# A change to a kernel

A Trainium2 kernel in raw Bass. Each change is traced through the code before it is run; then its result is given, and at the end why.

## The inputs

The reference program's inputs, by name, type and shape:

~~~text
L0_attn_x: float32 [16, 256, 128]
L0_attn_w_qkv: float32 [128, 384]
L0_attn_b_qkv: float32 [384]
L0_attn_w_fc: float32 [128, 128]
L0_attn_b_fc: float32 [128]
L0_ffn_gate_w: float32 [64, 128]
L0_ffn_gate_bias: float32 [64]
L0_ffn_Wg: float32 [64, 88, 128]
L0_ffn_Wu: float32 [64, 88, 128]
L0_ffn_Wd: float32 [64, 128, 88]
L0_ffn_Sg: float32 [176, 128]
L0_ffn_Su: float32 [176, 128]
L0_ffn_Sd: float32 [128, 176]
L0_c: float32 [16, 128]
L0_wmod: float32 [128, 768]
L1_attn_Wq: float32 [128, 128]
L1_attn_Wk: float32 [128, 128]
L1_attn_Wv: float32 [128, 128]
L1_attn_Wb: float32 [128, 16]
L1_attn_Wo: float32 [128, 128]
L1_attn_bo: float32 [128]
L1_ffn_router_w: float32 [128, 9]
L1_ffn_router_b: float32 [9]
L1_ffn_w1: float32 [8, 128, 512]
L1_ffn_w2: float32 [8, 512, 128]
L1_c: float32 [16, 128]
L1_wmod: float32 [128, 768]
~~~

## The kernel

This version passes the check below. Parts that the changes do not touch are left out, as marked.

~~~python
from contextlib import ExitStack
import numpy as np
import concourse.bass as bass
from concourse import mybir
F32 = mybir.dt.float32
BF16 = mybir.dt.bfloat16
F32R = mybir.dt.float32r
ALU = mybir.AluOpType
ACT = mybir.ActivationFunctionType
AX = mybir.AxisListType
P = 128
D = 128
BATCH, SEQ = 16, 256
TOK = BATCH * SEQ
TILES = TOK // P
HEADS, DEPTH = 16, 8
LN_EPS = 1e-5
BANK = 512
def ds(start, size):
    return bass.ds(start, size)
PARTS = 3
PAIRS = PARTS * PARTS
ROWS = PAIRS * DEPTH
ROWS_M = ROWS + PARTS
HALF = HEADS // 2
GROUP = 4
GROUPS = HEADS // GROUP
BUFS = 3
STACK_DMAS = PARTS * PARTS + PARTS
VW = 32
def attention(nc, T, x_fm, x_tm, mod):
    ident = T["ident"]
    w_qk, w_v, w_fc, bq_col, bk_col, bv_col = (T[k] for k in ("w_qk", "w_v", "w_fc", "bq_col", "bk_col", "bv_col"))
    ca1, sa, ga, ga_bfc = mod
    rstd, nmean = T["rstd"], T["mean"]
    with ExitStack() as ctx:
        def sb(name, shape, dt=F32):
            return ctx.enter_context(nc.sbuf_tensor(name, shape, dt))
        def sem(name):
            return ctx.enter_context(nc.semaphore(name))
        xn = sb("at_xn", [P, 2, D])
        hb = sb("at_h", [P, BUFS, SEQ])
        qk = sb("at_qk", [P, 2 * SEQ])
        rest = sb("at_rest", [P, 2 * SEQ])
        rest2 = sb("at_rest2", [P, 2 * SEQ])
        part = sb("at_part", [P, PARTS, 2 * SEQ], BF16)
        qs = sb("at_qs", [P, BUFS, HEADS, SEQ], BF16)
        ks = sb("at_ks", [P, BUFS, HEADS, SEQ], BF16)
        v1 = sb("at_v", [P, BUFS, 2, HEADS, VW])
        negm = sb("at_negm", [P, BUFS, 2, HALF, 2])
        nrow = sb("at_nrow", [HALF, SEQ])
        nrest = sb("at_nrest", [HALF, SEQ])
        nrest2 = sb("at_nrest2", [HALF, SEQ])
        nzero = sb("at_nzero", [HALF, SEQ])
        npart = sb("at_npart", [HALF, PARTS, SEQ], BF16)
        pt = sb("at_p", [P, 2 * GROUP, 2, SEQ])
        osb = sb("at_o", [P, GROUPS, SEQ])
        rden = sb("at_rden", [P, 2, HEADS])
        a_tm = sb("at_a", [P, 2, HEADS, DEPTH])
        a_fm = sb("at_afm", [P, SEQ])
        upd = sb("at_upd", [P, SEQ])
        bounce = nc.dram_tensor("qk_parts", [BUFS, 2, PARTS, DEPTH, HEADS, SEQ], BF16, kind="Internal").ap()
        nbounce = nc.dram_tensor("max_parts", [BUFS, 2, PARTS, HALF, SEQ], BF16, kind="Internal").ap()
        ps = T["psum"]
        P1, P2, OB, M0, M1 = [0, 1], [2, 3], (4, 5), 6, 7
        o_ps = ps[:, 4:6, :].rearrange("p a c -> p (a c)")
        filled = sem("at_filled")
        zero_filled = sem("at_zero_filled")
        xn_ready = sem("at_xn_ready")
        xt_done = sem("at_xt_done")
        h_ready = sem("at_h_ready")
        qk_proj = sem("at_qk_proj")
        qk_ready = sem("at_qk_ready")
        part_ready = sem("at_part_ready")
        rest_ready = sem("at_rest_ready")
        part_out = sem("at_part_out")
        stacked = sem("at_stacked")
        p1_done = sem("at_p1_done")
        max_done = sem("at_max_done")
        nrow_ready = sem("at_nrow_ready")
        nsplit = sem("at_nsplit")
        nrows_out = sem("at_nrows_out")
        nrows_in = [sem(f"at_nrows_in{i}") for i in range(2)]
        vn_done = sem("at_vn_done")
        v_ready = sem("at_v_ready")
        p2_done = sem("at_p2_done")
        exp_done = sem("at_exp_done")
        pv_done = sem("at_pv_done")
        o_ready = sem("at_o_ready")
        ot_done = sem("at_ot_done")
        rden_ready = sem("at_rden_ready")
        a_ready = sem("at_a_ready")
        at_done = sem("at_at_done")
        afm_ready = sem("at_afm_ready")
        fc_done = sem("at_fc_done")
        upd_ready = sem("at_upd_ready")
        x_added = sem("at_x_added")
        block = ctx.enter_context(nc.Block())
        def live(k):
            return {
# ... lines 101 to 106 stand in the diff
            with eng.Fori(0, (BATCH - 4) // BUFS) as i:
                for k in range(BUFS):
                    iteration(BUFS * i + 2 + k, 2 + k)
            for n in range(BATCH - 2, BATCH + 2):
                iteration(n, n)
        @block.tensor
        def _(pe):
            def transpose_negm(n, k, half, bank):
                pe.wait_ge(max_done, HEADS * n + HALF * (half + 1))
# ... lines 116 to 124 stand in the diff
                        if k > 0 or h >= 2:
                            pe.wait_ge(max_done, HEADS * n + h - 1)
                        for tt in range(2):
                            mm = pe.matmul(ps[:, P1[h % 2], tt * SEQ:(tt + 1) * SEQ],
                                           qs[0:ROWS, k % BUFS, h, tt * P:(tt + 1) * P], ks[0:ROWS, k % BUFS, h, :],
                                           start=True, stop=True)
                        mm.then_inc(p1_done, 1)
                    if f["p2"]:
                        m, j = n - 1, k - 1
                        if h % HALF == 0:
                            pe.wait_ge(nrows_in[h // HALF], 16 * (m + 1))
                        if j > 0 or h >= 2:
                            pe.wait_ge(exp_done, HEADS * m + h - 1)
                        for st in range(2):
                            mm = pe.matmul(ps[:, P2[h % 2], st * SEQ:(st + 1) * SEQ],
                                           ks[0:ROWS_M, j % BUFS, h, st * P:(st + 1) * P], qs[0:ROWS_M, j % BUFS, h, :],
                                           start=True, stop=True)
                        mm.then_inc(p2_done, 1)
            def pv(m, j, g):
                pe.wait_ge(exp_done, HEADS * m + GROUP * (g + 1))
                if g == 0:
                    pe.wait_ge(v_ready, m + 1)
                    if j > 0:
                        pe.wait_ge(o_ready, m)
                for st in range(2):
                    for c in range(GROUP):
                        h = GROUP * g + c
                        mm = pe.matmul(o_ps[VW * c:VW * (c + 1), g * SEQ:(g + 1) * SEQ],
                                       v1[:, j % BUFS, st, h, :], pt[:, h % (2 * GROUP), st, :],
                                       start=(st == 0), stop=(st == 1), tile_position=(0, VW * c))
                mm.then_inc(pv_done, 1)
            def iteration(n, k):
                f = live(k)
                if f["proj"]:
                    pe.wait_ge(h_ready, n + 2)
                    if live(k - 1)["p1"]:
                        pe.wait_ge(nrow_ready, 2 * n - 1)
                    for c in range(2):
# ... lines 163 to 171 stand in the diff
                            pe.wait_ge(upd_ready, n - 2)
                        for st in range(2):
                            mm = pe.matmul(ps[:, M1, st * P:(st + 1) * P], hb[:, k % BUFS, st * P:(st + 1) * P], w_v[:],
                                           start=True, stop=True)
                    if f["p2"]:
                        if not f["p1"]:
# ... lines 178 to 183 stand in the diff
                        pe.wait_ge(a_ready, n - 2)
                        pe.wait_ge(upd_ready, n - 2)
                    if f["proj"]:
                        pe.wait_ge(qk_ready, n + 2)
                    if f["p1"] or f["p2"]:
                        pe.wait_ge(v_ready, n + 1)
                        pe.wait_ge(nrow_ready, 2 * n)
                    for tt in range(2):
                        for g in range(GROUPS):
                            mm = pe.transpose(ps[:, M0 + tt, g * P:(g + 1) * P], osb[:, g, tt * P:(tt + 1) * P], ident[:])
                    mm.then_inc(ot_done, 1)
# ... lines 195 to 200 stand in the diff
                    elif f["proj"] and k >= -1:
                        pe.wait_ge(qk_ready, n + 2)
                    if f["xn"]:
                        pe.wait_ge(xn_ready, n + 3)
                        for tt in range(2):
                            mm = pe.transpose(ps[:, M0, tt * P:(tt + 1) * P], xn[:, tt, :], ident[:])
# ... lines 207 to 213 stand in the diff
                    pe.wait_ge(a_ready, n - 1)
                    for tt in range(2):
                        mm = pe.transpose(ps[:, M1, tt * P:(tt + 1) * P],
                                          a_tm[:, tt, :, :].rearrange("p h d -> p (h d)"), ident[:])
                    mm.then_inc(at_done, 1)
                scores(n, k, 3)
                if f["p2"]:
                    pv(n - 1, k - 1, 2)
                if f["tail"]:
                    pe.wait_ge(afm_ready, n - 1)
                    pe.matmul(ps[:, M1, 0:SEQ], w_fc[:], a_fm[:], start=True, stop=True).then_inc(fc_done, 1)
            run(pe, iteration)
        @block.vector
        def _(dve):
            def maxima(n, k, g):
                if not live(k)["p1"]:
                    return
                for h in range(GROUP * g, GROUP * (g + 1)):
                    dve.wait_ge(p1_done, HEADS * n + h + 1)
                    if h == 0 and k >= 2:
                        dve.wait_ge(vn_done, n)
                    nc.vector.tensor_reduce(negm[:, k % BUFS, h // HALF, h % HALF, :],
                                            ps[:, P1[h % 2], :].rearrange("p (t s) -> p t s", t=2),
                                            AX.X, ALU.max, negate=True).then_inc(max_done, 1)
            def iteration(n, k):
                f = live(k)
                if f["xn"]:
                    if k >= -1:
                        dve.wait_ge(xt_done, n + 2)
                    for tt in range(2):
                        t = 2 * n + 4 + tt
                        ins = nc.vector.tensor_scalar(xn[:, tt, :], x_tm[:, ds(t * D, D)], nmean[:, ds(t, 1)], rstd[:, ds(t, 1)],
                                                      ALU.subtract, ALU.mult)
                    ins.then_inc(xn_ready, 1)
                if f["proj"]:
                    dve.wait_ge(qk_proj, n + 2)
                    if k >= 0:
                        dve.wait_ge(part_ready, PARTS * (n + 1))
                    nc.vector.tensor_scalar(qk[:, 0:SEQ], ps[:, M0, 0:SEQ], bq_col[:, 0:1], None, ALU.add)
                    nc.vector.tensor_scalar(qk[:, SEQ:2 * SEQ], ps[:, M0, SEQ:2 * SEQ], bk_col[:, 0:1], None, ALU.add)\
                        .then_inc(qk_ready, 1)
                maxima(n, k, 0)
                if f["proj"]:
                    dve.wait_ge(part_ready, PARTS * (n + 1) + 1)
                    nc.vector.tensor_tensor(rest[:], qk[:], part[:, 0, :], ALU.subtract).then_inc(rest_ready, 1)
                maxima(n, k, 1)
                if f["proj"]:
                    dve.wait_ge(part_ready, PARTS * (n + 1) + 2)
                    nc.vector.tensor_tensor(rest2[:], rest[:], part[:, 1, :], ALU.subtract).then_inc(rest_ready, 1)
                if f["tail"]:
                    dve.wait_ge(ot_done, n - 1)
                    ov = ps[:, 6:8, :].rearrange("p t (h c) -> p (t h) c", c=VW)
                    nc.vector.reciprocal(rden[:].rearrange("p t h -> p (t h)"), ov[:, :, DEPTH]).then_inc(rden_ready, 1)
                    dve.wait_ge(rden_ready, n - 1)
                    if k >= 3:
                        dve.wait_ge(at_done, n - 2)
                    nc.vector.tensor_tensor(a_tm[:].rearrange("p t h d -> p (t h) d"), ov[:, :, 0:DEPTH],
                                            rden[:].rearrange("p t h -> p (t h)").unsqueeze(2).broadcast_to([P, 2 * HEADS, DEPTH]),
                                            ALU.mult).then_inc(a_ready, 1)
                maxima(n, k, 2)
                maxima(n, k, 3)
            nc.vector.memset(v1[:], 0.0).then_inc(filled, 1)
            nc.vector.memset(ks[64:ROWS_M, :, :, :], 1.0).then_inc(filled, 1)
            dve.wait_ge(filled, 2)
            nc.vector.memset(v1[:, :, :, :, DEPTH], 1.0).then_inc(filled, 1)
# ... lines 279 to 286 stand in the diff
                    nc.scalar.activation(pt[:, h % (2 * GROUP), :, :].rearrange("p s t -> p (s t)"), ps[:, P2[h % 2], :],
                                         ACT.Exp, scale=float(1.0 / np.sqrt(np.float32(DEPTH)))).then_inc(exp_done, 1)
            def cut(n, k, i):
                if i == 0:
                    act.wait_ge(qk_ready, n + 2)
                    if k >= 0:
                        act.wait_ge(part_out, 32 * (n + 1))
                else:
                    act.wait_ge(rest_ready, 2 * (n + 1) + i)
                nc.scalar.activation(part[:, i, :], (qk, rest, rest2)[i][:], ACT.Copy).then_inc(part_ready, 1)
            def iteration(n, k):
                f = live(k)
# ... lines 299 to 310 stand in the diff
                    if k >= 2:
                        act.wait_ge(pv_done, GROUPS * (n - 1))
                    nc.scalar.activation(v1[:, k % BUFS, :, :, 0:DEPTH],
                                         ps[:, M1, 0:SEQ].rearrange("p (s h d) -> p s h d", s=2, d=DEPTH), ACT.Copy)\
                        .then_inc(v_ready, 1)
                if f["p2"]:
                    if not f["p1"]:
# ... lines 318 to 329 stand in the diff
                        b = n + 2
                        nc.scalar.activation(hb[:, (k + 2) % BUFS, :], ps[:, M0, 0:SEQ], ACT.Identity, bias=sa[:, ds(b, 1)],
                                             scale=ca1[:, ds(b, 1)]).then_inc(h_ready, 1)
                    if f["p1"]:
                        if k > 0:
# ... lines 335 to 341 stand in the diff
                        act.wait_ge(fc_done, n - 2)
                    nc.scalar.activation(a_fm[:], ps[:, M1, 0:SEQ], ACT.Identity, bias=bv_col[:, 0:1]).then_inc(afm_ready, 1)
                if f["p2"]:
                    exps(n - 1, k - 1, 3)
                if f["tail"]:
                    b = n - 2
                    act.wait_ge(fc_done, n - 1)
                    if k >= 3:
                        act.wait_ge(x_added, n - 2)
                    nc.scalar.activation(upd[:], ps[:, M1, 0:SEQ], ACT.Identity, bias=ga_bfc[:, ds(b, 1)],
                                         scale=ga[:, ds(b, 1)]).then_inc(upd_ready, 1)
            act.wait_ge(filled, 3)
            run(act, iteration)
        @block.gpsimd
        def _(pool):
            def split_rows(n, k, half):
                c = 5 * (2 * n + half)
                pool.wait_ge(nrow_ready, 2 * n + half + 1)
                if k > 0 or half > 0:
                    pool.wait_ge(nrows_out, 16 * (2 * n + half))
                nc.gpsimd.tensor_tensor(npart[:, 0, :], nrow[:], nzero[:], ALU.add).then_inc(nsplit, 1)
                pool.wait_ge(nsplit, c + 1)
                nc.gpsimd.tensor_tensor(nrest[:], nrow[:], npart[:, 0, :], ALU.subtract).then_inc(nsplit, 1)
                pool.wait_ge(nsplit, c + 2)
                nc.gpsimd.tensor_tensor(npart[:, 1, :], nrest[:], nzero[:], ALU.add).then_inc(nsplit, 1)
                pool.wait_ge(nsplit, c + 3)
                nc.gpsimd.tensor_tensor(nrest2[:], nrest[:], npart[:, 1, :], ALU.subtract).then_inc(nsplit, 1)
                pool.wait_ge(nsplit, c + 4)
                nc.gpsimd.tensor_tensor(npart[:, 2, :], nrest2[:], nzero[:], ALU.add).then_inc(nsplit, 1)
            def iteration(n, k):
                f = live(k)
                if f["p2"]:
                    split_rows(n - 1, k - 1, 1)
                if f["p1"]:
                    split_rows(n, k, 0)
                if f["tail"]:
                    b = n - 2
                    pool.wait_ge(upd_ready, n - 1)
                    cols = x_fm[:, ds(b * SEQ, SEQ)]
                    nc.gpsimd.tensor_tensor(cols, cols, upd[:], ALU.add).then_inc(x_added, 1)
            nc.gpsimd.memset(nzero[:], 0.0).then_inc(zero_filled, 1)
            pool.wait_ge(zero_filled, 1)
            run(pool, iteration)
        @block.sync
        def _(sp):
            def held(name, x):
                if isinstance(x, int):
                    return x
# ... lines 390 to 396 stand in the diff
                        sp.dma_start(qs[r:r + DEPTH, buf, :, :], bounce[buf, 0, a]).then_inc(stacked, 16)
# ... lines 398 to 405 stand in the diff
                f = live(k)
                buf = (k + 1) % BUFS
                split1 = held(f"split1_{k}", 10 * n)
                split0 = held(f"split0_{k}", 10 * n + 5)
                cut = held(f"cut_{k}", PARTS * (n + 2))
                rows1 = held(f"rows1_{k}", 32 * n)
                rows0 = held(f"rows0_{k}", 32 * n + 16)
# ... lines 413 to 419 stand in the diff
                    for q in range(2):
                        sp.dma_start(bounce[buf, q].rearrange("a d h t -> (d h) a t"), part[:, :, q * SEQ:(q + 1) * SEQ])\
                            .then_inc(part_out, 16)
# ... lines 423 to 431 stand in the diff
MODS = 6
def setup(nc, T, A):
    with ExitStack() as ctx:
        def sb(name, shape, dt=F32):
            return ctx.enter_context(nc.sbuf_tensor(name, shape, dt))
        def sem(name):
            return ctx.enter_context(nc.semaphore(name))
        c_fm = sb("su_c", [P, 2, BATCH])
        cs = sb("su_cs", [P, 2, BATCH])
        wmod = sb("su_wmod", [P, 2, MODS * D])
        rot = sb("su_rot", [P, 2, PI_ALL, HEADS])
        w_in = sb("su_w", [P, 2 * D])
        b_in = sb("su_b", [1, 2 * D])
        b_rot = sb("su_brot", [1, 2 * D])
        t0 = sb("su_t0", [P, PI_ALL, HEADS])
        t1 = sb("su_t1", [P, PI_ALL, HEADS])
        u0 = sb("su_u0", [1, PI_ALL, HEADS])
        u1 = sb("su_u1", [1, PI_ALL, HEADS])
        one = sb("su_one", [1, 1])
        stats = sb("su_stats", [P, TILES, 6])
        var = sb("su_var", [P, TILES])
        dm = sb("su_dm", [P, TILES])
        sg = sb("su_sg", [P, 2 * 2, BATCH])
        ab = sb("su_ab", [P, 2 * 2, BATCH])
        ps = T["psum"]
        x_in = sem("su_x_in")
        c_in = sem("su_c_in")
        w_loaded = sem("su_w_loaded")
        silu_done = sem("su_silu_done")
        mod_done = sem("su_mod_done")
        bias_done = sem("su_bias_done")
        var_ready = sem("su_var_ready")
        std_ready = sem("su_std_ready")
        step = sem("su_step")
        rot_ready = sem("su_rot_ready")
        pool_done = sem("su_pool_done")
        block = ctx.enter_context(nc.Block())
        @block.sync
        def _(sp):
            sp.dma_start(T["x_tm"][:], A["x_tm"]).then_inc(x_in, 16)
            sp.dma_start(T["x_fm"][:], A["x_fm"]).then_inc(w_loaded, 16)
            sp.wait_ge(w_loaded, 16 * 10)
            sp.dma_start(T["w_gu"][:, WG:WU], A["wg"]).then_inc(T["ffn0_loaded"], 16)
            sp.dma_start(T["w_gu"][:, WU:WD], A["wu"]).then_inc(T["ffn0_loaded"], 16)
            for name in EARLY_LOADS:
                sp.dma_start(T[name][:], A[name]).then_inc(T["ffn0_loaded"], 16)
        @block.gpsimd
        def _(pool):
            pool.memset(one[:], 1.0).then_inc(pool_done, 1)
        @block.scalar
        def _(act):
            act.dma_start(c_fm[:], A["c_fm"]).then_inc(c_in, 16)
            act.dma_start(wmod[:], A["wmod"]).then_inc(c_in, 16)
            for dst, src in ((w_in[:], A["w_qk"]), (b_in[:], A["b_qk"]), (rot[:], A["rot"]), (T["w_v"][:], A["w_v"]),
                             (T["w_fc"][:], A["w_fc"]), (T["bv_col"][:], A["b_v"]), (T["bfc_col"][:], A["b_fc"]),
                             (T["ident"][:], A["ident"]), (T["bo_col"][:], A["b_o"])):
                act.dma_start(dst, src).then_inc(w_loaded, 16)
            act.wait_ge(c_in, 32)
            nc.scalar.activation(cs[:], c_fm[:], ACT.Silu).then_inc(silu_done, 1)
            act.wait_ge(var_ready, 1)
            nc.scalar.activation(dm[:], var[:], ACT.Sqrt).then_inc(std_ready, 1)
        @block.tensor
        def _(pe):
            pe.wait_ge(silu_done, 1)
            for l in range(2):
                for m in range(MODS):
                    at = (l * MODS + m) * BATCH
                    mm = pe.matmul(ps[:, 0, at:at + BATCH], wmod[:, l, m * D:(m + 1) * D], cs[:, l, :], start=True, stop=True)
            mm.then_inc(mod_done, 1)
            pe.wait_ge(rot_ready, 1)
            pe.wait_ge(pool_done, 1)
            for c in range(2):
                mm = pe.matmul(ps[:, 1, c:c + 1], b_rot[:, c * P:(c + 1) * P], one[:], start=True, stop=True)
            mm.then_inc(bias_done, 1)
        @block.vector
        def _(dve):
            n = 0
            dve.wait_ge(x_in, 16)
            for t in range(TILES):
                ins = nc.vector.bn_stats(stats[:, t, :], T["x_tm"][:, t * D:(t + 1) * D])
# ... lines 512 to 537 left out
            m = ps[:, 0, 0:2 * MODS * BATCH].rearrange("p (l k b) -> p l k b", k=3, b=BATCH)
# ... lines 539 to 560 left out
class LayerNorm:
    def __init__(self, nc, ctx, name, T, xc, hc, nt, bank, part):
        self.nc, self.T, self.xc, self.hc, self.part = nc, T, xc, hc, part
# ... lines 564 to 613 left out
    def act_h(self, act, c):
        act.wait_ge(self.n_fm, c + 1)
        for i in range(CB):
            b = CB * c + i
            ins = self.nc.scalar.activation(self.hc[:, i * SEQ:(i + 1) * SEQ], self.ps[:, i * SEQ:(i + 1) * SEQ], ACT.Identity,
                                            bias=self.T["shift"][:, self.part, ds(b, 1)],
                                            scale=self.T["scale1"][:, self.part, ds(b, 1)])
# ... lines 621 to 623 left out
class Steps:
    def __init__(self, eng, sem, base=0):
        self.eng, self.sem, self.base, self.n = eng, sem, base, 0
    def done(self, ins, wait=True):
        ins.then_inc(self.sem, 1)
        self.n += 1
        if wait:
            self.eng.wait_ge(self.sem, self.base + self.n)
# ... lines 632 to 635 left out
EHALF = EXPERTS // 2
TAKEN = -1.0e30
def route0(nc, T, A):
    x_fm, h_fm, ps = T["x_fm"], T["h_fm"], T["psum"]
    with ExitStack() as ctx:
# ... lines 641 to 671 left out
        def _(sp):
            sp.dma_start(gate_w[:], A["gate_w"]).then_inc(loaded, 16)
            sp.dma_start(gate_b[:], A["gate_b"]).then_inc(loaded, 16)
            sp.dma_start(less[:], A["less8"]).then_inc(loaded, 16)
            routed = ROUTED_TILES * D
            sp.dma_start(T["sel"][0:PARTS * EHALF], A["sel"]).then_inc(T["ffn0_loaded"], 16)
            sp.dma_start(T["w_d"][:, 0:routed], A["wd"]).then_inc(T["ffn0_loaded"], 16)
            sp.dma_start(T["w_d"][0:SHARED_ROWS, routed:HT * D], A["sd"]).then_inc(T["ffn0_loaded"], 16)
        @block.tensor
        def _(pe):
            pe.wait_ge(loaded, 48)
            def chunk(c, first):
# ... lines 684 to 687 left out
                if not first:
# ... lines 689 to 693 left out
            with pe.Fori(1, CHUNKS) as c:
# ... lines 695 to 709 left out
            with pe.Fori(1, CHUNKS // 2) as i:
# ... lines 711 to 713 left out
        def _(act):
            def chunk(c, first):
                if not first:
                    act.wait_ge(ln.x_tm, c)
                nc.scalar.activation(xc[:], cols(x_fm, c), ACT.Copy).then_inc(xc_ready, 1)
                ln.act_std(act, c)
                if not first:
# ... lines 721 to 724 left out
            with act.Fori(1, CHUNKS) as c:
# ... lines 726 to 728 left out
            def keep(c, k):
                act.wait_ge(tr_done, c + 1)
                nc.scalar.activation(T["rw"][0:PARTS * EHALF, 0, ds(c * CHUNK, CHUNK)], ps[0:PARTS * EHALF, 2 + 2 * (k % 2), :], ACT.Copy)\
                    .then_inc(tr_kept[0], 1)
            with act.Fori(0, CHUNKS // 2) as i:
# ... lines 734 to 736 left out
        def _(dve):
# ... lines 738 to 746 left out
            with dve.Fori(0, CHUNKS) as c:
# ... lines 748 to 788 left out
            part = lambda i: parts[:, :, :, i, :].rearrange("p t g e -> p (t g) e")
            half = lambda t: t[:].rearrange("p (t e) -> p t e", e=EHALF)
            s.done(v.tensor_copy(part(0), half(w1)))
            s.done(v.tensor_tensor(half(w0), half(w1), part(0), ALU.subtract))
            s.done(v.tensor_copy(part(1), half(w0)))
            s.done(v.tensor_tensor(half(w1), half(w0), part(1), ALU.subtract))
            v.tensor_copy(part(2), half(w1)).then_inc(cut, 1)
# ... lines 796 to 799 left out
            with dve.Fori(0, CHUNKS // 2) as i:
# ... lines 801 to 843 left out
def experts(nc, T, A, out):
# ... lines 845 to 847 left out
    with ExitStack() as ctx:
# ... lines 849 to 939 left out
        V_SLOT = {22: (0, 0, 0), 23: (0, 0, 1), 25: (0, 1, 0), 26: (0, 1, 1),
# ... lines 941 to 955 left out
        def run(eng, block0, block1):
            for c in range(3):
                block0(c, c)
            with eng.Fori(3, CHUNKS - 1) as c:
# ... lines 960 to 963 left out
            with eng.Fori(PEELED1, CHUNKS) as q:
# ... lines 965 to 976 left out
        def part(at):
            return weights_at(T, at, P, "_r")
        @block.sync
        def _(sp):
            sp.wait_ge(wl_done, HT * (CHUNKS - 1) + T1)
            sp.dma_start(weights_at(T, w1_low(0), T1 * P), A["w1"]).then_inc(T["ffn1_loaded"], 16)
            sp.dma_start(weights_at(T, w2_low(0), T1 * P), A["w2"]).then_inc(T["ffn1_loaded"], 16)
            for c in range(CHUNKS):
                sp.wait_ge(x_done, c + 1)
                sp.dma_start(cols(out, c), cols(x_fm, c)).then_inc(stored, 16)
            sp.wait_ge(stored, 16 * CHUNKS)
        @block.tensor
        def _(pe):
            pe.wait_ge(T["ffn0_loaded"], 16 * FFN0_LOADS)
            def three(out, w_hi, w_lo, x_hi, x_lo, first=True, last=True):
                pe.matmul(out, w_hi, x_hi, start=first, stop=False)
# ... lines 993 to 1002 left out
            def tile(c, j, k):
# ... lines 1004 to 1016 left out
                elif k > 0 and j == 1:
# ... lines 1018 to 1083 left out
            def down1(c, j, k):
# ... lines 1085 to 1093 left out
                mm = three(ps[:, ACC, :], part(w2_high(j)), part(w2_low(j)), m_hi[:, s, :], m_lo[:, s, :], j == 0, j == T1 - 1)
                if j == T1 - 1:
                    mm.then_inc(acc1_done, 1)
            def up1(c, j, k):
# ... lines 1098 to 1110 left out
                three(ps[:, HB[j % 2], :], part(w1_high(j)), part(w1_low(j)), h_hi[:], h_lo[:]).then_inc(up1_done, 1)
            def block1(c, k):
                for j in range(T1):
# ... lines 1114 to 1123 left out
                    elif j >= LAG1:
                        down1(c, j - LAG1, k)
                    elif k > 0:
# ... lines 1127 to 1134 left out
                    elif j > 0 and j % F1T == 0:
# ... lines 1136 to 1140 left out
        def _(act):
            a = nc.scalar.activation
            def h_high(n, c):
                a(h_hi[:], cols(h_fm, c), ACT.Copy).then_inc(hh_done, 1)
            def weights_high(j):
                a(w_ring[:, slot(j), 0, :, 0:rows(j)], gate_up(j), ACT.Copy).then_inc(wh_done, 1)
            def w1_highs(j):
# ... lines 1148 to 1151 left out
                a(part(w1_high(j)), weights_at(T, w1_low(j), P), ACT.Copy).then_inc(w1h_done, 1)
            def jobs(c, k, j):
                f = live(k)
                if f["a"]:
                    m = c - 1
                    if j == 3:
                        act.wait_ge(x_new, m + 1)
                        a(cols(x_fm, m), xc[:], ACT.Copy).then_inc(x_kept, 1)
# ... lines 1160 to 1165 left out
                    if 12 <= j < 12 + CT:
# ... lines 1167 to 1174 left out
                        a(vv[:, t, :], side[:, 2 * D:3 * D], ACT.Copy)
                        a(beta[:, t, :], side[:, 3 * D:QKV1], ACT.Copy).then_inc(pr_kept, 1)
# ... lines 1177 to 1179 left out
                if f["b"]:
                    m = c - 2
                    if j == 17:
                        act.wait_ge(yt_done, m + 1)
                        a(y_fm[:], side, ACT.Copy).then_inc(yfm_done, 1)
# ... lines 1185 to 1191 left out
                    if j == 23:
                        act.wait_ge(xb_done, m + 1)
                        a(cols(x_fm, m), xc[:], ACT.Copy).then_inc(xb_kept, 1)
# ... lines 1195 to 1201 left out
                    if j == 40:
                        act.wait_ge(g1t_done, m + 1)
                        a(g1[0:PARTS * E1, ds(m * CHUNK, CHUNK)], side[0:PARTS * E1, :], ACT.Copy).then_inc(g1_kept, 1)
# ... lines 1205 to 1219 left out
            def hidden_high(c, j):
                act.wait_ge(m_done, T1 * c + j + 1)
                a(m_hi[:, j % RING1, :], hm[:, j % 2, :], ACT.Copy).then_inc(mh_done, 1)
            def block1(c, k):
                for j in range(T1):
# ... lines 1225 to 1234 left out
                    if k == 0:
# ... lines 1236 to 1239 left out
                        for i in w2_tiles(j):
                            a(part(w2_high(i)), weights_at(T, w2_low(i), P), ACT.Copy).then_inc(w2h_done, 1)
                    if j > 0:
                        hidden_high(c, j - 1)
                    elif k > 0:
# ... lines 1245 to 1253 left out
        def _(dve):
# ... lines 1255 to 1263 left out
            def low_of(low, high, high_done, low_done, j):
                dve.wait_ge(high_done, j + 1)
                v.tensor_tensor(part(low(j)), weights_at(T, low(j), P), part(high(j)).bitcast(F32), ALU.subtract).then_inc(low_done, 1)
            def product_sum(out, z, half):
                at = slice(half * D // 2, (half + 1) * D // 2)
                return v.tensor_reduce(out[:, at], prod[:, z].rearrange("p h v k -> p (h v) k")[:, at], AX.X, ALU.add)
            def y_sum(m, s, z, half):
                dve.wait_ge(pool_step, pool_at(m, s, QUERY[z]))
                product_sum(y_tm[:, LT * s + z, :], z, half).then_inc(y_done, 1)
# ... lines 1273 to 1306 left out
            def jobs(c, k, j):
                f = live(k)
                if f["a"]:
# ... lines 1310 to 1334 left out
                    if j in V_SLOT:
                        s, z, half = V_SLOT[j]
                        dve.wait_ge(pool_step, pool_at(m, s, KEY[z]))
                        product_sum(vbar[:, z, :], z, half).then_inc(vbar_done, 1)
# ... lines 1339 to 1401 left out
            def block1(c, k):
                for j in range(T1):
# ... lines 1404 to 1418 left out
                    elif k > 0:
# ... lines 1420 to 1433 left out
        def _(pool):
# ... lines 1435 to 1439 left out
            heads = lambda ap: ap.rearrange("p (h v) -> p h v", v=DEPTH)
            def chunk(m, first):
# ... lines 1442 to 1450 left out
                for s in range(CB):
                    at = base + NORM + PRODUCTS * s
                    for z in range(LT):
                        if not (first and s == 0):
                            pool.wait_ge(y_done, 2 * (CT * m + LT * s - LT + z + 1))
                        tt(prod[:, z], state[:, z], tall(phi[:, 1, LT * s + z]), ALU.mult).then_inc(pool_step, 1)
                    for z in range(LT):
# ... lines 1458 to 1462 left out
                        tt(heads(uz), heads(uz), beta[:, t, :].unsqueeze(2).broadcast_to([P, HEADS, DEPTH]), ALU.mult).then_inc(u_step, 1)
                        pool.wait_ge(u_step, 2 * (CT * m + t) + 2)
                        tt(prod[:, z], wide(heads(uz)), tall(key), ALU.mult).then_inc(pool_step, 1)
# ... lines 1466 to 1471 left out
            with pool.Fori(1, CHUNKS) as m:
# ... lines 1473 to 1476 left out
def adaln_two_blocks(nc, *args):
    A, out = dict(zip(NAMES, args[:-1])), args[-1]
    with ExitStack() as ctx:
# ... lines 1480 to 1484 left out
        for name, shape in dict(x_fm=[P, TOK], h_fm=[P, TOK], ident=[P, P], bq_col=[P, 1], bk_col=[P, 1], bv_col=[P, 1],
                                bfc_col=[P, 1], bo_col=[P, 1], shift=[P, 4, BATCH], scale1=[P, 4, BATCH], gate=[P, 4, BATCH],
                                ga_bfc=[P, BATCH], ga_bo=[P, BATCH], wqkv=[P, QKV1], wo=[P, D], wr=[P, E1], b_r1=[P, E1],
# ... lines 1488 to 1492 left out
        T["psum"] = ctx.enter_context(nc.psum_tensor("psum", [P, 8, BANK], F32))
# ... lines 1494 to 1497 left out
        with ExitStack() as first:
            for name, shape in dict(mean=[P, TILES], rstd=[P, TILES], w_qk=[P, 2 * D], w_v=[P, D], w_fc=[P, D]).items():
                sb(name, shape, scope=first)
# ... lines 1501 to 1553 left out
def kernel(**inputs):
# ... lines 1555 to 1564 left out
    return np.ascontiguousarray(np.asarray(r.results[0]["out"]).T).reshape(BATCH, SEQ, D)
~~~

## The check

Each version is built for the chip and then run in the instruction-level simulator with its race detector on. The run must end, and the outputs must be finite and agree with the reference within bounds. A version can fail by a data race, a semaphore race, a deadlock, NaN or inf, wrong values, a read of memory that it has not written, or a refusal by the build. The simulator fills memory that was never written with NaN and refuses most reads of bytes that still belong to an earlier tile.

## Change 1, to the kernel above

~~~diff
--- before.py
+++ after.py
@@ -101,6 +101,9 @@
                 "xn": 0 <= k + 2 < BATCH, "proj": 0 <= k + 1 < BATCH, "p1": 0 <= k < BATCH,
                 "p2": 0 <= k - 1 < BATCH, "tail": 0 <= k - 2 < BATCH,
             }
+        def heads(g, part=None):
+            first = GROUP * g + (GROUP // 2 if part == 1 else 0)
+            return range(first, first + (GROUP if part is None else GROUP // 2))
         def run(eng, iteration):
             for n in range(-2, 2):
                 iteration(n, n)
@@ -116,9 +119,9 @@
                 for tt in range(2):
                     mm = pe.transpose(ps[0:HALF, bank, SEQ + tt * P:SEQ + (tt + 1) * P], negm[:, k % BUFS, half, :, tt], ident[:])
                 return mm
-            def scores(n, k, g):
+            def scores(n, k, g, part=None):
                 f = live(k)
-                for h in range(GROUP * g, GROUP * (g + 1)):
+                for h in heads(g, part):
                     if f["p1"]:
                         if h == 0:
                             pe.wait_ge(stacked, 16 * STACK_DMAS * (n + 1))
@@ -163,9 +166,7 @@
                         mm = pe.matmul(ps[:, M0, c * SEQ:(c + 1) * SEQ], w_qk[:, c * P:(c + 1) * P], hb[:, (k + 1) % BUFS, :],
                                        start=True, stop=True)
                     mm.then_inc(qk_proj, 1)
-                scores(n, k, 0)
-                if f["tail"]:
-                    pv(n - 2, k - 2, GROUPS - 1)
+                scores(n, k, 0, 0)
                 if f["p1"] or f["p2"]:
                     if f["p1"]:
                         if k >= 3:
@@ -178,6 +179,9 @@
                             pe.wait_ge(upd_ready, n - 2)
                         mm = transpose_negm(n - 1, k - 1, 1, M1)
                     mm.then_inc(vn_done, 1)
+                if f["tail"]:
+                    pv(n - 2, k - 2, GROUPS - 1)
+                scores(n, k, 0, 1)
                 if f["tail"]:
                     pe.wait_ge(o_ready, n - 1)
                     if k >= 3:
@@ -195,6 +199,7 @@
                 scores(n, k, 1)
                 if f["p2"]:
                     pv(n - 1, k - 1, 0)
+                scores(n, k, 2, 0)
                 if f["p1"] or f["xn"]:
                     if f["tail"]:
                         pe.wait_ge(a_ready, n - 1)
@@ -207,7 +212,7 @@
                     if f["p1"]:
                         mm = transpose_negm(n, k, 0, M0)
                     mm.then_inc(xt_done, 1)
-                scores(n, k, 2)
+                scores(n, k, 2, 1)
                 if f["p2"]:
                     pv(n - 1, k - 1, 1)
                 if f["tail"]:
@@ -279,8 +284,8 @@
             run(dve, iteration)
         @block.scalar
         def _(act):
-            def exps(n, k, g):
-                for h in range(GROUP * g, GROUP * (g + 1)):
+            def exps(n, k, g, part=None):
+                for h in heads(g, part):
                     act.wait_ge(p2_done, HEADS * n + h + 1)
                     if h % GROUP == 0 and (k > 0 or g >= 2):
                         act.wait_ge(pv_done, GROUPS * n + g - 1)
@@ -299,12 +304,7 @@
                 if f["proj"]:
                     cut(n, k, 0)
                 if f["p2"]:
-                    exps(n - 1, k - 1, 0)
-                if f["tail"]:
-                    act.wait_ge(pv_done, GROUPS * (n - 1))
-                    if k >= 3:
-                        act.wait_ge(ot_done, n - 2)
-                    nc.scalar.activation(osb[:].rearrange("p g t -> p (g t)"), o_ps, ACT.Copy).then_inc(o_ready, 1)
+                    exps(n - 1, k - 1, 0, 0)
                 if f["p1"] or f["p2"]:
                     act.wait_ge(vn_done, n + 1)
                 if f["p1"]:
@@ -318,12 +318,21 @@
                         nc.scalar.sem_inc(v_ready, 1)
                     act.wait_ge(nsplit, 5 * (2 * n - 1))
                     nc.scalar.activation(nrow[:], ps[0:HALF, M1, SEQ:2 * SEQ], ACT.Copy).then_inc(nrow_ready, 1)
+                if f["tail"]:
+                    act.wait_ge(pv_done, GROUPS * (n - 1))
+                    if k >= 3:
+                        act.wait_ge(ot_done, n - 2)
+                    nc.scalar.activation(osb[:].rearrange("p g t -> p (g t)"), o_ps, ACT.Copy).then_inc(o_ready, 1)
+                if f["p2"]:
+                    exps(n - 1, k - 1, 0, 1)
                 if f["proj"]:
                     cut(n, k, 1)
                 if f["p2"]:
                     exps(n - 1, k - 1, 1)
                 if f["proj"]:
                     cut(n, k, 2)
+                if f["p2"]:
+                    exps(n - 1, k - 1, 2, 0)
                 if f["p1"] or f["xn"]:
                     act.wait_ge(xt_done, n + 3)
                     if f["xn"]:
@@ -335,7 +344,7 @@
                             act.wait_ge(nsplit, 5 * 2 * n)
                         nc.scalar.activation(nrow[:], ps[0:HALF, M0, SEQ:2 * SEQ], ACT.Copy).then_inc(nrow_ready, 1)
                 if f["p2"]:
-                    exps(n - 1, k - 1, 2)
+                    exps(n - 1, k - 1, 2, 1)
                 if f["tail"]:
                     act.wait_ge(at_done, n - 1)
                     if k >= 3:
@@ -390,7 +399,7 @@
                 r = sp.alloc_register(name)
                 sp.reg_mov(r, x)
                 return sp.snap(r)
-            def load_stacks(buf):
+            def load_stacks(buf, between):
                 for a in range(PARTS):
                     for b in range(PARTS):
                         r = DEPTH * (PARTS * a + b)
@@ -398,8 +407,11 @@
                     r = DEPTH * PARTS * a
                     sp.dma_start(ks[r:r + DEPTH * PARTS, buf, :, :],
                                  bounce[buf, 1].rearrange("b d h t -> (b d) h t")).then_inc(stacked, 16)
+                    between[a]()
+            def store_rows(buf, half, split):
+                sp.wait_ge(nsplit, split)
+                sp.dma_start(nbounce[buf, half].rearrange("i h t -> h i t"), npart[:]).then_inc(nrows_out, 16)
             def load_rows(buf, half, out):
-                sp.dma_start(nbounce[buf, half].rearrange("i h t -> h i t"), npart[:]).then_inc(nrows_out, 16)
                 sp.wait_ge(nrows_out, out)
                 sp.dma_start(qs[ROWS:ROWS_M, buf, HALF * half:HALF * (half + 1), :], nbounce[buf, half]).then_inc(nrows_in[half], 16)
             def iteration(n, k):
@@ -413,7 +425,7 @@
                 seen = held(f"seen_{k}", HEADS * n + 1)
                 out = held(f"out_{k}", 32 * (n + 2))
                 if f["p2"]:
-                    sp.wait_ge(nsplit, split1)
+                    store_rows((k - 1) % BUFS, 1, split1)
                     load_rows((k - 1) % BUFS, 1, rows1)
                 if f["proj"]:
                     sp.wait_ge(part_ready, cut)
@@ -423,9 +435,13 @@
                     if f["p1"]:
                         sp.wait_ge(p1_done, seen)
                     sp.wait_ge(part_out, out)
-                    load_stacks(buf)
-                if f["p1"]:
-                    sp.wait_ge(nsplit, split0)
+                    nothing = lambda: None
+                    if f["p1"]:
+                        load_stacks(buf, (nothing, lambda: store_rows(k % BUFS, 0, split0), lambda: load_rows(k % BUFS, 0, rows0)))
+                    else:
+                        load_stacks(buf, (nothing, nothing, nothing))
+                elif f["p1"]:
+                    store_rows(k % BUFS, 0, split0)
                     load_rows(k % BUFS, 0, rows0)
             sp.wait_ge(filled, 3)
             run(sp, iteration)
~~~

### Trace

**Step 1. Hunks in order.**
1. `heads(g, part)`: yields all 4 heads of a group, its first two, or its last two.
2. PE `scores` takes `part`.
3. PE: `scores(n, k, 0, 0)` comes before the v/negm block (bank 7, `vn_done`). `pv(n-2, k-2, 3)` (bank 5) and heads 2, 3 come after it.
4. PE: heads 8, 9 move before the `xt_done` block (bank 6); heads 10, 11 stay after.
5. ACT `exps` takes `part`.
6. ACT: exps 0, 1; then the v1 and nrow copies; then the osb copy (`o_ready`); then exps 2, 3. Exps 8, 9 move before the `xt_done` wait.
7. SP: `load_stacks` gains callbacks. `store_rows` is split from `load_rows`, and half 0 goes between stack DMAs (`nsplit`, `nrows_out`, `nrows_in`, `stacked`).

**Step 2. Head sets.** `heads(0,0)` = 0,1; `heads(0,1)` = 2,3; `heads(2,0)` = 8,9; `heads(2,1)` = 10,11. PE and ACT split identically, so `p1_done`, `p2_done` and `exp_done` still count in head order, 16 per iteration. DVE keeps whole groups in the same head order. The `h % GROUP == 0` wait falls only in part 0, and part 1 follows it on the same queue.

**Step 3. Does the v block reach bank 7 too early?** It used to follow all of scores 0 and pv. Bank 7's last user in iteration n-1 with a tail is the fc matmul, read by the upd activation. The block waits `upd_ready, n - 2`; at n=5 that is 3, and iteration 4 writes b=2, the third increment. At n=1 and n=2 there is no earlier fc, and the prior readers are ACT's v and nrow copies. PE's projection has waited `nrow_ready, 2 * n - 1`: at n=1 value 1 (iteration 0's last nrow copy), at n=2 value 3. That increment sits on an ACT instruction behind the bank-7 copies, and the Trainium skill calls the ScalarE queue strict FIFO. At n=15 there is no projection, but `upd_ready` 13 covers it. At n=16 the same wait is under `if not f["p1"]`. Lines 172 to 174 are partly unseen but unchanged.

`transpose_negm(n-1, k-1, 1, M1)` waits `max_done` 16(n-1)+16 = 16n, which DVE reaches at the end of iteration n-1. It needs no head of iteration n.

**Step 4. Can ACT's v1 wait now deadlock?** ACT holds `act.wait_ge(pv_done, GROUPS * (n - 1))` before the v1 copy for k≥2, so it needs pv(n-2,3), which PE now issues after `vn_done`. At n=5 the value is 16. PE, after vn, runs pv(3,3), which waits `exp_done` 16·3+16 = 64, reached by exps(3,3) in ACT's iteration 4. PE does not wait for `v_ready` or `o_ready` between, since g=3 skips that branch. So pv completes and ACT proceeds. At n=2 the value is 4, from pv(0,3), whose tail is live at k=2.

**Step 5. The rest of the ring through one middle iteration, n=5, m=4.**
- PE heads 0, 1: p1 waits `max_done` 79 and 80; p2 waits `exp_done` 63 and 64. All come from iteration 4. `nrows_in[0]` 80 comes from SP iteration 4.
- ACT: cut 0, then exps 0, 1 (`pv_done` 15, pv(3,2), end of PE iteration 4), then `vn_done` 6, v1, nrow (`nsplit` 45, Pool iteration 4), osb (`pv_done` 16).
- PE heads 2, 3 wait `exp_done` 65 and 66, given by exps 0, 1, which precede ACT's vn wait. ACT's exps 2, 3 then have their p2. PE's `o_ready` 4 wait follows those heads and osb was issued earlier on ACT.
- PE ot waits `v_ready` 6 and `nrow_ready` 10, both before osb on ACT, so bank 7 is free.
- DVE: heads 0–3, rest (cut 0), heads 4–7, then rest2 (cut 1). ACT's cut 1 needs rest, which needs only heads 0–3. ACT's exps 4–7 need `pv_done` 16.
- PE pv(4,0) needs `exp_done` 68 and `o_ready` 4. Met.

**Step 6. Heads 8, 9 before the xt block.** p1 waits `max_done` 87, 88 (heads 6, 7). DVE does these before its tail, so a_tm's wait on `ot_done` blocks nothing PE needs: ot is issued before scores 1. p2 waits `nrows_in[1]` 80: ACT's nrow in step 5 gives `nrow_ready` 10, Pool splits half 1 of 4, and SP stores and loads it at the head of iteration 5. `exp_done` 71, 72 come from exps 6, 7. ACT's exps 8, 9 need `pv_done` 17, pv(4,0), issued just before these heads; slots 0, 1 of `pt` were read by exactly that pv. Then xt waits `a_ready` 4 and `max_done` 88; DVE's heads 8, 9 come after a_tm, so no circle. PE heads 10, 11 wait `exp_done` 73, 74, which ACT gives before its `xt_done` wait. Group 3 follows as heads 10, 11 are exponentiated before ACT's `at_done` wait.

**Step 7. SP.** At k=5 the order is: a=0 (4 DMAs), a=1 (4), wait `nsplit` 55 and store half 0, a=2 (4), wait `nrows_out` 176, load half 0. Does `nsplit` 55 need the stacks still unissued? It needs ACT's nrow after xt of iteration 5; PE iteration 5 reads only stacks of n=5 and n=4, while these are for n=6. ACT's next cut waits `part_out`, already awaited above. No circle.

Counts: twelve DMAs, 192 per iteration, unchanged. `nrows_out`: half 1 of 4 brings 160 = rows1, half 0 of 5 brings 176 = rows0. Each store has its wait before the next store, so no mixed increments. Pool's npart overwrite waits `nrows_out`.

k=-1: projection without p1, all callbacks empty. k=15: `elif` runs store and load. k=16: only half 1. No row pair is lost.

**Step 8. Overwrites by those DMAs.** Stacks for 6 go to slot 0, last read as data of 3 by p2 in iteration 4; `seen` = `p1_done` 81 stands before them, and PE matmuls complete in program order per the Trainium skill. load_rows writes qs rows 72–74 of slot 2, read as data of 2 in iteration 3, covered by the `nsplit` wait. The rows touched by concurrent stacks lie in another slot.

**Step 9. Ends.** At n=17 only the tail runs: pv(15,3) waits `exp_done` 256; osb waits `pv_done` 64; PE waits `o_ready` 16. All reached. v1 (slot k%3) and osb keep their `pv_done` and `ot_done` waits. The later osb write against pv(n-1,0) is closed by `pe.wait_ge(o_ready, m)`.

**Step 10. Weighing.** No cycle and no unordered access was found. The riskiest new placement is ACT's v1 wait before the relocated pv, closed by `pe.wait_ge(exp_done, HEADS * m + GROUP * (g + 1))` being met in the prior iteration; next is the early bank-7 write, closed by `upd_ready`. The forecast is a pass, with residual doubt from unseen unchanged lines.

Verdict before the run: it passes the check (chance of passing: 90 in 100).

### Result

The version failed with a data race.

~~~text
PsumBankConflict: PSUM bank conflict (core 0): PE WRITE(psum) and the earlier Activation READ(psum) both use PSUM bank 7, partitions 0-31, and nothing orders them: the earlier instruction is Activation instruction #125 and engine PE is only synchronized with Activation instructions through #124.
Prior Instruction I-2635 : ACT Activation out=[dt.float32@at_upd_set:[[256, 128], [1, 256]]] in=[dt.float32@psum_set+3584:[[4096, 128], [1, 256]], dt.float32@ga_bfc_set:R[Activation_tmp_2631][[16, 128], [1, 1]], dt.float32@gate_set:R[Activation_tmp_2633][[64, 128], [1, 1]], 0] func=ActivationFunctionType.Identity  update:S[at_upd_ready]++1
Current Instruction I-466 :  PE Matmult out=[dt.float32@psum_set+3584:[[4096, 128], [1, 128]]] in=[dt.float32@w_v_set:[[128, 128], [1, 128]], dt.float32@at_h_set+512:[[768, 128], [1, 128]]] start_tensor_calc=True stop_tensor_calc=True tile_size=(128, 128) tile_position=(0, 0) 
~~~

## Trying a fix

PE's first v matmul writes bank 7 from `at_h_set+512`, slot 2 of `hb`, while ACT's `upd` read, Activation #125, is unordered; PE knows ACT through #124. The loop calls `iteration(BUFS * i + 2 + k, 2 + k)`, so n = 5, 8, 11 run with k = 2, and `if k >= 3` omits `pe.wait_ge(upd_ready, n - 2)`. At n = 5, heads 2 and 3 used to supply the order through `exp_done` 65 and 66, signalled after iteration 4's `upd`. Placing only `scores(n, k, 0, 0)` before the v block leaves `exp_done` 63 and 64, both before that `upd`. A repair must order the write after that `upd`; supplying `upd_ready` 3 before the write is one way. Admitting k = 2 does so and keeps the early placement. The other printed k >= 3 guards remain covered by later waits such as `o_ready`, `pv_done` and `ot_done`.

~~~diff
--- before.py
+++ after.py
@@ -170,5 +170,5 @@
                 if f["p1"] or f["p2"]:
                     if f["p1"]:
-                        if k >= 3:
+                        if k >= 2:
                             pe.wait_ge(upd_ready, n - 2)
                         for st in range(2):
~~~

At n = 2 the wait asks for 0 and passes; at n = 5, 8 and 11 it asks for 3, 6 and 9, the count after the previous iteration's `upd`. PE has already issued the `fc` matmul that this read needs, so no circle arises. The remaining risks are the extra register expression, a wait for zero, and a second fault in the moved DMAs that the first one hid. None was found in the printed lines, so a pass is likely. Chance of passing: 88 in 100.

The patched version passed the check.

The pass confirms that the missing `upd_ready` wait was the fault the detector met; the patched version was not run on a chip. The patch cures it. Only the v block's overlap with the previous `upd`, which was the race, goes; the regrouping stays. "Later waits" is false: the `o_ready`, `pv_done` and `ot_done` waits stand before the guards they cover. No printed line shows another place to mend.

## Why change 1 failed

A guard on `k` is decided while the kernel is built, so one loop body serves every n that it runs. Heads 2 and 3 had hidden the gap through PE's program order. A chip could be harmed: the Trainium skill's PSUM page says a TensorE write that meets a ScalarE read in one bank and quadrant raises an error and mostly gives the reader wrong data; an early overwrite loses the fc result.

The trace in hindsight. Step 3 is wrong: "The block waits `upd_ready, n - 2`; at n=5 that is 3". It gave `k` the value of n, and no such wait was emitted for that body. Step 4 used n=5 under `k >= 2`, where the difference does not show.

Step 3 noted that the block "used to follow all of scores 0 and pv" but never asked what order those heads supplied. Step 5 had the counts for heads 0 to 3 and did not set them against the `upd` of iteration 4.

Step 3 also calls lines 172 to 174 "partly unseen", but the guard, its wait and the v matmul are all printed. Step 10 repeats the false closure, "closed by `upd_ready`"; the patched version makes it true.

Step 9's claim that osb keeps its `ot_done` wait holds for the source line and for the ends, but its `k >= 3` guard omits that wait at n=5, again k=2, before and after the change. There `pv_done` 16, from a PE instruction after iteration 4's transposes, supplies the order. Step 7's "At k=5" should be n=5, k=2; the slot numbers of Step 8 hold.

To carry over. When a block is moved ahead of other work in a loop whose guards test a build-time index, work out that index for each body and check which waits are really emitted. Then list the order that the overtaken instructions' own waits had supplied.
